# A change to a kernel

A Trainium2 kernel in raw Bass. Each change is traced through the code before it is run; then its result is given, and at the end why.

## The inputs

From the reference program:

~~~python
kernel_name = 'mk_adaln_ffn_d1_seqx_r2_6d4edf'
~~~

The reference program's inputs, by name, type and shape:

~~~text
x: float32 [2, 2048, 512]
cond_64: float32 [2, 64]
mask_BxS_bf1: bool [2, 2048]
L0_cond_g_norm: float32 [512]
L0_cond_Wq: float32 [512, 1024]
L0_cond_Wkv: float32 [512, 128]
L0_cond_q_scale: float32 [64]
L0_cond_k_scale: float32 [64]
L0_cond_null_attn_bias: float32 [16]
L0_cond_w0: float32 [1, 512]
L0_cond_b0: float32 [512]
L0_cond_g0: float32 [512]
L0_cond_w1: float32 [512, 512]
L0_cond_b1: float32 [512]
L0_cond_g1: float32 [512]
L0_cond_w2: float32 [512, 16]
L0_cond_b2: float32 [16]
L0_cond_Wout: float32 [1024, 512]
L0_cond_g_out: float32 [512]
L0_ffn_packed_weight: int32 [65536]
L0_ffn_weight_scale: float32 [1]
L0_ffn_bias: float32 [512]
~~~

## The kernel

This version passes the check below. Parts that the changes do not touch are left out, as marked.

~~~python
from contextlib import ExitStack
import concourse.bass as bass
from concourse import mybir
from concourse.alu_op_type import AluOpType as ALU
F32 = mybir.dt.float32
F16 = mybir.dt.float16
BF16 = mybir.dt.bfloat16
I32 = mybir.dt.int32
U8 = mybir.dt.uint8
ACT = mybir.ActivationFunctionType
AX = mybir.AxisListType
P = 128
B = 2
S = 2048
D = 512
H = 16
DH = 64
KC = D // P
NT = S // P
NB = S // 512
QKW = H * DH + DH
V0 = QKW + H
PROJ = V0 + DH
REST = PROJ - H * DH
VW = DH + 1
VS = 2 * DH + 1
EPS = 1e-5
WSCALE = 64.0
UNIT = 64.0
SCORE = 8.0 / UNIT ** 2
HEADROOM = 15.0
MASKED = -30000.0
LEAD = 256
TABW = LEAD + S
TW = S
NEARER = (0, 1, 5, 9)
ROUND = 1.5 * 2.0 ** 23
HALVED = 0.5 / UNIT
LEAST = (1e-12 * WSCALE * HALVED) ** 2
HP = H // 2
BLOCKS = tuple(reversed(range(NB)))
UNITS = [(i, j) for i in BLOCKS for j in range(4 * i + 4)]
NU = len(UNITS)
RING = 10
LRING = 8
WORK = 16928
OUT_AT = 4096
LATE_AT = 12288
LAG = 6
JOIN = 15
Q_BANK = (0, 2)
REST_BANK = 4
PASSES = ((0, 0), (0, 1), (1, 0))
WHOLE_KEYS = (3,)
WHOLE = tuple(k for k, (i, j) in enumerate(UNITS) if j in WHOLE_KEYS and j < 4 * i)
POOL_LOW = tuple(k for k in range(NU) if k not in WHOLE)
SUMS = 3
SUM_TILES = (range(0, 3), range(3, 6), range(6, 8))
LATE = (0, 0, 1)
NULLS = {UNITS.index((i, 4 * i + 1)): i for i in BLOCKS}
DRAINS = {UNITS.index((i, 4 * i + 1 + q)) + LAG + LATE[q] + 1: (i, q) for i in BLOCKS for q in range(3)}
STORES = {UNITS.index((i, 4 * i + 3)) + LAG + LATE[2] + 2: i for i in BLOCKS}
def unit(k):
    i, j = UNITS[k]
    return i, j, P * max(0, j - 4 * i)
def turn(i):
    return NB - 1 - i
def sum_bank(i, q):
    return 4 + (SUMS * turn(i) + q) % 4
def since(eng, semaphore, count):
    if count > 0:
        eng.wait_ge(semaphore, count)
def steps(*phases):
    for s in range(max(at + NT + max(lag for _, lag in stages) for at, stages in phases)):
        for at, stages in phases:
            for stage, lag in stages:
                t = s - at - lag
                if 0 <= t < NT:
                    stage(t, t % 2)
def build(nc, x, cond, mask, g_norm, Wq, Wkv, q_scale, k_scale, null_bias, w0, b0, g0, w1, b1, g1,
          w2, b2, Wout, g_out, packed, w_scale, f_bias, out):
    table = nc.dram_tensor("bias_table", (H, TABW), F32, kind="Internal").ap()
    with ExitStack() as ctx:
        def sb(name, shape, dt):
            return ctx.enter_context(nc.sbuf_tensor(name, shape, dt))
        def sem(name):
            return ctx.enter_context(nc.semaphore(name))
        ps = ctx.enter_context(nc.psum_tensor("ps", [P, 8, 512], F32))
# ... lines 89 to 107 left out
        null_v = sb("null_v", [P, VW], F32)
# ... lines 109 to 118 left out
        p_null = sb("p_null", [P, NT, H], F32)
        tab = sb("tab", [P, 2, TW], F32)
# ... lines 121 to 155 left out
        probs = carve(work, RING, 1024).rearrange("p r (e c) -> p r e c", e=2)
# ... lines 157 to 159 left out
        null_tmp = carve(work, 2, 8 * VW).rearrange("p u (t d) -> p u t d", t=8)
        o_part = carve(work, 8, VW)
        o_sum = carve(work, 2, 8 * DH).rearrange("p u (t d) -> p u t d", t=8)
# ... lines 163 to 174 left out
        rec = sb("rec", [P, 2, 8], F32)
# ... lines 176 to 241 left out
        M = [{n: sem(f"m{l}_{n}") for n in ("h", "q", "rstd", "g", "s", "T", "Tc", "mm")}
             for l in range(2)]
        centre, w_sums, w_centred = (sem(n) for n in ("centre", "w_sums", "w_centred"))
        bias_row, bias_most, bias_chain, bias_done, shift_mm, null_shift_ok, table_stored = (sem(n) for n in (
            "bias_row", "bias_most", "bias_chain", "bias_done", "shift_mm", "null_shift_ok", "table_stored"))
        b_proj, b_qc = [sem(f"b_proj{part}") for part in range(3)], sem("b_qc")
        b_xd, b_qd = ([sem(f"{n}{u}") for u in range(2)] for n in ("b_xd", "b_qd"))
# ... lines 249 to 252 left out
        mask_ready, mask_mm, ones_set, b_sall = (sem(n) for n in ("mask_ready", "mask_mm", "ones_set", "b_sall"))
        b_qn, b_kn, b_hi, b_khi, b_lo, b_klo, b_turned, b_cd, b_snd, b_pn = (sem(n) for n in (
            "b_qn", "b_kn", "b_hi", "b_khi", "b_lo", "b_klo", "b_turned", "b_cd", "b_snd", "b_pn"))
        tab_ld, scored, biased, expd, pv_done, summed, null_ready, o_part_in, o_added, o_rec, o_stored = (
            sem(n) for n in ("tab_ld", "scored", "biased", "expd", "pv_done", "summed", "null_ready", "o_part_in",
                             "o_added", "o_rec", "o_stored"))
        low_pool, b_vh, b_vl, b_vw = (sem(n) for n in ("low_pool", "b_vh", "b_vl", "b_vw"))
# ... lines 260 to 263 left out
        c_y1, c_y2, c_yq, c_f, c_xb, c_fin = (sem(n) for n in (
            "c_y1", "c_y2", "c_yq", "c_f", "c_xb", "c_fin"))
        CB = 2 * NU
        passed = sem("passed")
        def alone(eng):
            eng.sem_inc(passed, 1)
        SPLIT_Q = {5 + 3 * c: c for c in range(KC)}
        SPLIT_O = {6 + 3 * c: c for c in range(KC)}
        block = ctx.enter_context(nc.Block())
        @block.sync
        def _(sp):
            sp.sem_inc(tab_ld, 16)
            def bc(a):
                return a.partition_broadcast(P)
# ... lines 278 to 301 left out
            def batch(b):
                def load_x(t, u):
                    since(sp, b_xTl, NT * b + t - 1)
                    alone(sp)
                    sp.dma_start(x_in[:, u, :], x[b, t * P:(t + 1) * P, :]).then_inc(x_ld[u], 16)
                    if b == 0 and t == 7:
                        sp.wait_ge(bias_done, 1)
                        alone(sp)
                        sp.dma_start(table, bias_t).then_inc(table_stored, 16)
                def turn_x(t, u):
                    g = NT * b + t
                    sp.wait_ge(b_xTl, g + 1)
                    for n in range(3):
                        since(sp, b_proj[n], g - 1)
                    sp.dma_start_transpose(xT[:, u, :, :, :].rearrange("p a c r -> p (a c) r"),
                                           xhl[:, u, :, :].rearrange("p a n -> p (a n)")).then_inc(b_xd[u], 16)
                def turn_q(t, u):
                    g = NT * b + t
                    if t == 0 and b:
                        sp.wait_ge(c_low, NT * b)
                    elif t == 0:
                        sp.wait_ge(M[1]["mm"], NT)
                    sp.wait_ge(b_lo, g + 1)
                    sp.dma_start_transpose(qT[:, :, t * P:(t + 1) * P],
                                           qhl[:, u, :, :].rearrange("p h w -> p (h w)")).then_inc(b_qd[u], 16)
                def attend():
                    sp.wait_ge(table_stored, 16)
                    for n in range(3):
                        sp.wait_ge(b_proj[n], NT * (b + 1))
                    with sp.Fori(0, HP) as hp:
                        for i in BLOCKS:
                            k = UNITS.index((i, 4 * i + 3))
                            sp.wait_ge(biased, (b * HP + hp - 1) * NU + k + 1 + CB)
                            sp.wait_ge(tab_ld, 16 * ((b * HP + hp) * NB + turn(i)) + 16)
                            alone(sp)
                            src = bass.AP(table.tensor, hp * (2 * TABW) + 1 + P + 512 * i, [[1, P], [TABW, 2], [1, 512]])
                            sp.dma_start(tab[:, :, 512 * i:512 * i + 512], src).then_inc(tab_ld, 16)
                    sp.wait_ge(expd, (b + 1) * HP * NU)
                    alone(sp)
                def reload_x(t, u):
                    sp.wait_ge(c_xb, NT * b + t + 1)
                    alone(sp)
                    sp.dma_start(x_re[:, u, :], x[b, (NT - 1 - t) * P:(NT - t) * P, :]).then_inc(c_xr[u], 16)
                def turn_o(t, u):
                    g = NT * b + t
                    if t == 0:
                        sp.wait_ge(pv_done, (b + 1) * HP * NU + RING)
                    sp.wait_ge(c_low, g + 1)
                    sp.wait_ge(c_z, g + 1)
                    sp.dma_start_transpose(oT[:, u, :, :, :].rearrange("p a c r -> p (a c) r"),
                                           o_hl[:, u, :, :].rearrange("p a n -> p (a n)")).then_inc(c_Td[u], 16)
                def turn_y(t, u):
                    g = NT * b + t
                    sp.wait_ge(c_yq, g + 1 + 1)
                    sp.wait_ge(c_f, g + 1)
                    sp.dma_start_transpose(yT[:, u, :, :], yq[:, u, :]).then_inc(c_yTd[u], 16)
                return [(load_x, 0), (turn_q, 6), (turn_x, 1)], attend, [(turn_y, 4), (reload_x, 3), (turn_o, 0)]
            project0, attend0, output0 = batch(0)
            project1, attend1, output1 = batch(1)
            steps((0, project0))
# ... lines 362 to 366 left out
        def _(pool):
# ... lines 368 to 440 left out
            def batch(b):
                def b_power(t, u):
                    pool.wait_ge(b_ve, NT * b + t + 1)
                    pool.tensor_tensor(rstd[:, u, :], ve[:, u, :], minus_half[:, 0:1],
                                       ALU.pow).then_inc(b_rstd, 1)
                def b_klow(t, u):
                    pool.wait_ge(b_khi, NT * b + t + 1)
                    pool.tensor_tensor(khl[:, u, 2:4, :], kn[:, u, :].unsqueeze(1).to_broadcast([P, 2, DH]),
                                       khl[:, u, 0:2, :], ALU.subtract).then_inc(b_klo, 1)
                def b_low(t, u):
                    pool.wait_ge(b_hi, NT * b + t + 1)
                    pool.tensor_tensor(q_part(u, 1), qn[:, u, :].rearrange("p (g e d) -> p g e d", e=2, d=DH),
                                       q_part(u, 0), ALU.subtract).then_inc(b_lo, 1)
                def b_xlow(t, u):
                    pool.wait_ge(b_xTh, NT * b + t + 1)
                    pool.tensor_tensor(xhl[:, u, 1, :], xn[:, u, :], xhl[:, u, 0, :], ALU.subtract).then_inc(b_xTl, 1)
                project = [(b_xlow, 1), (b_low, 5), (b_power, 0), (b_klow, 4)]
                def low_part(hp, k):
                    n = (b * HP + hp) * NU + k
                    i, j, c0 = unit(k)
                    r = k % RING
                    pool.wait_ge(expd, n + 1)
                    pool.wait_ge(pv_done, n + 1 + RING - LRING)
                    pool.tensor_tensor(low[:, k % LRING, :, c0:512], probs[:, r, :, c0:512], high[:, r, :, c0:512],
                                       ALU.subtract).then_inc(low_pool, 1)
                def attend():
                    pool.wait_ge(b_pn, b + 1)
                    alone(pool)
                    with pool.Fori(0, HP) as hp:
                        for k in POOL_LOW:
                            low_part(hp, k)
                def o_lows(t, u):
                    tile = NT - 1 - t
                    pool.wait_ge(c_high, NT * b + t + 1)
                    pool.tensor_tensor(o_hl[:, u, 1, :].rearrange("p (h d) -> p h d", d=DH),
                                       o_all[:, :, tile, :],
                                       o_hl[:, u, 0, :].rearrange("p (h d) -> p h d", d=DH), ALU.subtract
                                       ).then_inc(c_low, 1)
                def c_power(t, u):
                    pool.wait_ge(c_ve, NT * b + t + 1)
                    pool.wait_ge(c_as, NT * b + t + 1)
                    pool.tensor_tensor(rstd[:, u, :], ve[:, u, :], minus_half[:, 0:1],
                                       ALU.pow).then_inc(c_rstd, 1)
                def c_resid(t, u):
                    if t == 0:
                        pool.wait_ge(pv_done, (b + 1) * HP * NU + RING)
                    pool.wait_ge(c_xr[u], 8 * (NT * b + t - u) + 16)
                    pool.wait_ge(c_fin, NT * b + t + 1)
                    pool.tensor_tensor(xb[:, u, :], x_re[:, u, :], fbias_b[:, :], ALU.add).then_inc(c_xb, 1)
                return project, attend, [(c_power, 3), (o_lows, 0), (c_resid, 5)]
# ... lines 491 to 498 left out
        def _(act):
# ... lines 500 to 550 left out
            def batch(b):
# ... lines 552 to 591 left out
                def b_keys(t, u):
                    act.wait_ge(b_turned, NT * b + t + 1 + 2)
                    act.copy(kT[:, :, t * P:(t + 1) * P], ps[:, 7, 0:2 * P].rearrange("p (a r) -> p a r", r=P)
                             ).then_inc(b_cd, 1)
                def b_vhigh(t, u):
                    g = NT * b + t
# ... lines 598 to 600 left out
                    if t in WHOLE_KEYS:
                        at = vals_w[:, WHOLE_KEYS.index(t), :]
                        act.activation(at[:, 0:DH], ps[:, 7, 2 * P:2 * P + DH], ACT.Copy, scale=mask_r[:, g:g + 1]
                                       ).then_inc(b_vw, 1)
                        act.activation(at[:, DH:VW], mask_r[:, g:g + 1], ACT.Copy, scale=WSCALE).then_inc(b_vw, 1)
                    act.activation(vals[:, t, 0:DH], ps[:, 7, 2 * P:2 * P + DH], ACT.Copy, scale=mask_r[:, g:g + 1]
                                   ).then_inc(b_vh, 1)
                project = [(b_rest, 3), (b_vhigh, 4), (b_xhigh, 1), (b_ksquare, 3), (b_square, 3), (b_keys, 5),
                           (b_high, 4), (b_rootof, 3), (b_khigh, 4)]
                def exps(hp, k):
                    n = (b * HP + hp) * NU + k
                    i, j, c0 = unit(k)
                    act.wait_ge(biased, n + 1 + CB)
                    act.activation(probs[:, k % RING, :, c0:512], probs[:, k % RING, :, c0:512], ACT.Exp
                                   ).then_inc(expd, 1)
                def null_part(hp, i):
                    m = (b * HP + hp) * NB + turn(i)
                    act.wait_ge(o_added, 3 * m + 3)
                    for t in range(8):
                        last = act.activation(null_tmp[:, i % 2, t, :], null_v[:, :], ACT.Copy,
                                              scale=p_null[:, 4 * i + t // 2, bass.ds(2 * hp + t % 2, 1)])
                    last.then_inc(null_ready, 1)
                def store_o(hp, i):
                    m = (b * HP + hp) * NB + turn(i)
                    act.wait_ge(o_rec, m + 2)
                    act.wait_ge(o_added, 3 * m + 3 + 6)
                    for t in range(8):
                        last = act.activation(o_all[:, bass.ds(2 * hp + t % 2, 1), 4 * i + t // 2, :].squeeze(1),
                                              o_sum[:, i % 2, t, :], ACT.Copy, scale=rec[:, i % 2, t:t + 1])
                    last.then_inc(o_stored, 1)
                def heads(hp, first):
                    for k in range(NU):
                        exps(hp, k)
                        if k in NULLS:
                            null_part(hp, NULLS[k])
                        if k in STORES:
                            store_o(hp, STORES[k])
                        if not first and k + NU in STORES:
                            store_o(hp - 1, STORES[k + NU])
                def attend():
                    act.wait_ge(b_sall, b + 1)
                    act.activation(p_null[:, :, :], p_null[:, :, :], ACT.Exp).then_inc(b_pn, 1)
                    heads(0, True)
                    with act.Fori(1, HP) as hp:
                        heads(hp, False)
                    store_o(HP - 1, BLOCKS[-2])
                    act.wait_ge(o_stored, (b + 1) * HP * NB + 2 - 1)
                    act.wait_ge(pv_done, (b + 1) * HP * NU + RING - (RING - 4))
                def store_last(t, u):
                    if t:
                        return
                    store_o(HP - 1, BLOCKS[-1])
                    act.wait_ge(o_stored, (b + 1) * HP * NB + 2)
                def o_highs(t, u):
                    since(act, c_Td[u], 16 * ((NT * b + t) // 2))
                    act.copy(o_hl[:, u, 0, :].rearrange("p (h d) -> p h d", d=DH),
                             o_all[:, :, NT - 1 - t, :]).then_inc(c_high, 1)
# ... lines 658 to 671 left out
        def _(dve):
# ... lines 673 to 765 left out
            def m_setup(t, u):
                if t < 4:
                    (w1_means, second_vector, lambda: (ternary_weights(), small_setup()), null_key)[t]()
# ... lines 769 to 803 left out
            def batch(b):
# ... lines 805 to 828 left out
                def b_least(t, u):
                    dve.wait_ge(b_sr, NT * b + t + 1)
                    dve.tensor_tensor(ss[:, u, :], ss[:, u, :], least[:, :], ALU.max).then_inc(b_ss, 1)
# ... lines 832 to 863 left out
                def b_values(t, u):
# ... lines 865 to 867 left out
                    dve.scalar_tensor_tensor(out=vals[:, t, VW:VS], in0=v,
                                             scalar=mask_r[:, g:g + 1],
                                             in1=vals[:, t, 0:DH], op0=ALU.mult,
                                             op1=ALU.subtract).then_inc(b_vl, 1)
                project = [(ones, 3), (b_norm, 1), (b_null, 5), (b_lengths, 4), (b_values, 4), (b_unit, 4), (b_stat, 0),
                           (b_sum, 3), (b_key, 4), (b_least, 3)]
                def bias(hp, k):
                    n = (b * HP + hp) * NU + k
                    i, j, c0 = unit(k)
                    if i == BLOCKS[0] and j in NEARER:
                        dve.wait_ge(tab_ld, 16 * ((b * HP + hp) * NB + NEARER.index(j) + 1) + 16)
                    dve.wait_ge(scored, n + 1)
                    dve.wait_ge(pv_done, n + 1)
                    x0 = 512 * i - P * j + c0
                    dve.scalar_tensor_tensor(out=probs[:, k % RING, :, c0:512],
                                             in0=ps[:, 2 * (k % 2):2 * (k % 2) + 2, c0:512], scalar=SCORE,
                                             in1=tab[:, :, x0:x0 + 512 - c0], op0=ALU.mult, op1=ALU.add
                                             ).then_inc(biased, 1)
                def drain(hp, i, q):
                    m = (b * HP + hp) * NB + turn(i)
                    if q == 2:
                        dve.wait_ge(pv_done, (b * HP + hp) * NU + UNITS.index((i, 4 * i + 3)) + 1 + RING)
                    else:
                        dve.wait_ge(summed, 2 * m + q + 1)
                    if q == 0:
                        dve.wait_ge(null_ready, m + 1)
                        dve.wait_ge(o_stored, m + 1)
                    t0, n = SUM_TILES[q].start, len(SUM_TILES[q])
                    acc = ps[:, sum_bank(i, q), 0:n * VS].rearrange("p (t d) -> p t d", d=VS)
                    part = o_part[:, t0:t0 + n, :]
                    dve.wait_ge(o_rec, m + 1)
                    dve.wait_ge(o_added, 3 * m + q + 4)
                    dve.tensor_tensor(part, acc[:, :, 0:VW], null_tmp[:, i % 2, t0:t0 + n, :], ALU.add).then_inc(o_part_in, 1)
                    dve.wait_ge(o_part_in, 3 * m + q + 1)
                    dve.tensor_tensor(o_sum[:, i % 2, t0:t0 + n, :], acc[:, :, VW:VS], part[:, :, 0:DH], ALU.add
                                      ).then_inc(o_added, 1)
                    if q == 2:
                        dve.reciprocal(rec[:, i % 2, :], o_part[:, :, DH]).then_inc(o_rec, 1)
                def heads(hp, first):
                    for k in range(NU):
                        if k in DRAINS:
                            drain(hp, *DRAINS[k])
                        if not first and k + NU in DRAINS:
                            drain(hp - 1, *DRAINS[k + NU])
                        bias(hp, k)
                def attend():
                    dve.wait_ge(null_shift_ok, 1)
                    dve.wait_ge(b_snd, NT * (b + 1) + 2)
                    dve.scalar_tensor_tensor(out=p_null[:, :, :], in0=p_null[:, :, :], scalar=SCORE,
                                             in1=null_shift[:, :].unsqueeze(1).to_broadcast([P, NT, H]),
                                             op0=ALU.mult, op1=ALU.add).then_inc(b_sall, 1)
                    for u in range(2):
                        dve.wait_ge(c_out[u], 16 * (NT // 2) * b + 16)
                    heads(0, True)
                    with dve.Fori(1, HP) as hp:
                        heads(hp, False)
                    for k in sorted(DRAINS):
                        if k >= NU:
                            drain(HP - 1, *DRAINS[k])
                def c_stat(t, u):
                    g = NT * b + t
                    dve.wait_ge(c_z, g + 1 + 2)
                    dve.bn_stats(stats[:, u, :], ps[:, 2 + u, :]).then_inc(c_st, 1)
                    dve.wait_ge(c_st, g + 1)
                    alone(dve)
                    dve.bn_aggr(mv[:, u, :], stats[:, u, :]).then_inc(c_mv, 1)
                    dve.wait_ge(c_mv, g + 1)
                    dve.tensor_scalar(ve[:, u, :], mv[:, u, 1:2], EPS * WSCALE ** 2, None, ALU.add
                                      ).then_inc(c_ve, 1)
# ... lines 937 to 982 left out
        def _(pe):
# ... lines 984 to 1034 left out
            def batch(b):
                def b_project(*columns):
                    def f(t, u):
                        g = NT * b + t
                        if g == 0:
                            pe.wait_ge(wq_low, KC)
                            pe.wait_ge(wo_low, 2 * KC)
                            pe.wait_ge(rest_done, 1)
                        pe.wait_ge(b_xd[u], 16 * (g // 2 + 1))
                        for n in columns:
                            w = (512, 512, REST)[n]
                            if n == 2:
                                since(pe, b_qc, g)
                            else:
                                pe.wait_ge(b_qn, g + 1)
                            if g == 0:
                                pe.wait_ge(*((M[0]["Tc"], NT), (M[1]["Tc"], NT), (bias_row, NT - 1))[n])
                            elif g == 1 and n < 2:
                                pe.wait_ge(M[1]["h"], NT)
                            elif t == 1 and n < 2:
                                pe.wait_ge(c_zn, NT * b + 2)
                            bank = REST_BANK if n == 2 else Q_BANK[u] + n
                            for k, (rows, cols) in enumerate(PASSES):
                                for c in range(KC):
                                    right = wq[:, cols, c, 512 * n:512 * n + w] if n < 2 else w_rest[:, cols, c, :]
                                    last = pe.matmul(ps[:, bank, 0:w], xT[:, u, rows, c, :], right,
                                                     start=k == c == 0, stop=k == len(PASSES) - 1 and c == KC - 1)
                            last.then_inc(b_proj[n], 1)
                    return f
                def b_turn_k(t, u):
                    g = NT * b + t
                    pe.wait_ge(b_klo, g + 1)
                    pe.wait_ge(b_cd, g + 1)
                    pe.wait_ge(b_vl, g + 1 + min(t + 2, NT) - t)
                    for a in range(2):
                        last = pe.matmul(ps[:, 7, a * P:(a + 1) * P],
                                         khl[:, u, 2 * a:2 * a + 2, :].rearrange("p a d -> p (a d)"),
                                         flip16[:, :], start=True, stop=True)
                    last.then_inc(b_turned, 1)
                def b_turn_v(t, u):
                    g = NT * b + t
                    pe.wait_ge(b_qc, g + 1)
                    pe.wait_ge(b_vl, g + 1)
                    since(pe, b_cd, g)
                    pe.matmul(ps[:, 7, 2 * P:2 * P + DH], flip[:, :], rest[:, u, DH + H:REST], start=True, stop=True).then_inc(b_vT, 1)
                project = [(b_project(2), 3), (b_project(1), 3), (b_turn_v, 4), (b_project(0), 3), (b_turn_k, 5)]
                def score(hp, k):
                    n = (b * HP + hp) * NU + k
                    i, j, c0 = unit(k)
                    pe.wait_ge(biased, n - 1 + CB)
                    for e in range(2):
                        pe.matmul(ps[:, 2 * (k % 2) + e, c0:512], kT[:, 0, j * P:(j + 1) * P],
                                  qT[:, 2 * hp + e, 512 * i + c0:512 * i + 512], start=True, stop=False)
                    for e in range(2):
                        last = pe.matmul(ps[:, 2 * (k % 2) + e, c0:512], kT[:, 1, j * P:(j + 1) * P],
                                         qT[:, 2 * hp + e, 512 * i + c0:512 * i + 512], start=False, stop=True)
                    last.then_inc(scored, 1)
                def weigh(hp, k, q):
                    n = (b * HP + hp) * NU + k
                    i, j, c0 = unit(k)
                    m = (b * HP + hp) * NB + turn(i)
                    tiles = [t for t in SUM_TILES[q] if t // 2 >= j - 4 * i]
                    if not tiles:
                        return
                    rings = (k % RING, k % LRING)
                    if j == 0:
                        pe.wait_ge(o_added, 3 * m + q + 3)
                    pe.wait_ge(expd, n + 1)
                    if k in WHOLE:
                        for t in tiles:
                            last = pe.matmul(
                                ps[:, sum_bank(i, q), (t % SUMS) * VS:(t % SUMS) * VS + VW],
                                probs[:, rings[0], t % 2, (t // 2) * P:(t // 2 + 1) * P],
                                vals_w[:, WHOLE_KEYS.index(j), :], start=False, stop=False, skip_group_check=True)
                        if q == 2:
                            last.then_inc(pv_done, 1)
                        return
                    for part, parts in enumerate((high, low)):
                        if part:
                            pe.wait_ge(low_pool, (b * HP + hp) * len(POOL_LOW) + POOL_LOW.index(k) + 1)
                        for t in tiles:
                            s, e = t // 2, t % 2
                            w = (VS, VW)[part]
                            last = pe.matmul(
                                ps[:, sum_bank(i, q), (t % SUMS) * VS:(t % SUMS) * VS + w],
                                parts[:, rings[part], e, s * P:(s + 1) * P], vals[:, j, 0:w],
                                start=(part == 0 and j == 0 and t % SUMS == 0),
                                stop=(part == 1 and j == 4 * i + s), skip_group_check=True)
                    if q == 2:
                        last.then_inc(pv_done, 1)
                    elif j == 4 * i + 1 + q:
                        last.then_inc(summed, 1)
                def weigh_slot(hp, s):
                    for late, qs in ((1, (2,)), (0, (0, 1))):
                        k = s - LAG - late
                        for q in qs:
                            if 0 <= k < NU:
                                weigh(hp, k, q)
                            elif k < 0 and hp:
                                weigh(hp - 1, k + NU, q)
                def attend():
                    pe.wait_ge(b_cd, NT * (b + 1) + 1)
                    pe.wait_ge(b_vl, NT * (b + 1) + 1)
                    pe.wait_ge(ones_set, b + 1)
                    pe.wait_ge(b_vw, 2 * len(WHOLE_KEYS) * (b + 1))
                    pe.wait_ge(b_pn, b + 1)
                    for u in range(2):
                        pe.wait_ge(b_qd[u], 16 * (NT // 2) * (b + 1))
                    for hp in range(HP):
                        for k in range(NU):
                            score(hp, k)
                            weigh_slot(hp, k)
                    for k in range(NU, NU + LAG + 1):
                        weigh_slot(HP - 1, k)
                def c_project(t, u):
                    g = NT * b + t
                    pe.wait_ge(c_Td[u], 16 * (g // 2 + 1))
                    pe.wait_ge(c_zn, g + 1)
                    for k, (rows, cols) in enumerate(PASSES):
                        for c in range(2 * KC):
                            last = pe.matmul(ps[:, 2 + u, :], oT[:, u, rows, c, :], wout[:, cols, c, :],
                                             start=k == c == 0, stop=k == len(PASSES) - 1 and c == 2 * KC - 1)
                    last.then_inc(c_z, 1)
                def c_ternary(t, u):
                    g = NT * b + t
# ... lines 1160 to 1173 left out
_INS = ["x", "cond_64", "mask_BxS_bf1", "L0_cond_g_norm", "L0_cond_Wq", "L0_cond_Wkv", "L0_cond_q_scale",
# ... lines 1175 to 1177 left out
def kernel(**inputs):
# ... lines 1179 to 1183 left out
    for name in _INS:
# ... lines 1185 to 1188 left out
        args.append(nc.dram_tensor(f"in_{name}", a.shape, mybir.dt.from_np(a.dtype), kind="ExternalInput").ap())
    args.append(nc.dram_tensor("out_x", (B, S, D), F32, kind="ExternalOutput").ap())
# ... lines 1191 to 1194 left out
~~~

## The check

Each version is built for the chip and then run in the instruction-level simulator with its race detector on. The run must end, and the outputs must be finite and agree with the reference within bounds. A version can fail by a data race, a semaphore race, a deadlock, NaN or inf, wrong values, a read of memory that it has not written, or a refusal by the build. The simulator fills memory that was never written with NaN and refuses most reads of bytes that still belong to an earlier tile.

## Change 1, to the kernel above

~~~diff
--- before.py
+++ after.py
@@ -38,35 +38,42 @@
 HALVED = 0.5 / UNIT
 LEAST = (1e-12 * WSCALE * HALVED) ** 2
 HP = H // 2
-BLOCKS = tuple(reversed(range(NB)))
-UNITS = [(i, j) for i in BLOCKS for j in range(4 * i + 4)]
-NU = len(UNITS)
+NU = sum(4 * i + 4 for i in range(NB))
 RING = 10
 LRING = 8
 WORK = 16928
 OUT_AT = 4096
 LATE_AT = 12288
 LAG = 6
+FIRST = 4
 JOIN = 15
 Q_BANK = (0, 2)
 REST_BANK = 4
 PASSES = ((0, 0), (0, 1), (1, 0))
 WHOLE_KEYS = (3,)
-WHOLE = tuple(k for k, (i, j) in enumerate(UNITS) if j in WHOLE_KEYS and j < 4 * i)
-POOL_LOW = tuple(k for k in range(NU) if k not in WHOLE)
 SUMS = 3
 SUM_TILES = (range(0, 3), range(3, 6), range(6, 8))
 LATE = (0, 0, 1)
-NULLS = {UNITS.index((i, 4 * i + 1)): i for i in BLOCKS}
-DRAINS = {UNITS.index((i, 4 * i + 1 + q)) + LAG + LATE[q] + 1: (i, q) for i in BLOCKS for q in range(3)}
-STORES = {UNITS.index((i, 4 * i + 3)) + LAG + LATE[2] + 2: i for i in BLOCKS}
-def unit(k):
-    i, j = UNITS[k]
-    return i, j, P * max(0, j - 4 * i)
-def turn(i):
-    return NB - 1 - i
-def sum_bank(i, q):
-    return 4 + (SUMS * turn(i) + q) % 4
+class Order:
+    def __init__(self, blocks, first_null):
+        self.blocks = tuple(blocks)
+        self.units = [(i, j) for i in self.blocks for j in range(4 * i + 4)]
+        at = self.units.index
+        self.whole = tuple(k for k, (i, j) in enumerate(self.units) if j in WHOLE_KEYS and j < 4 * i)
+        self.pool_low = tuple(k for k in range(NU) if k not in self.whole)
+        self.nulls = {at((i, 4 * i + 1)): i for i in self.blocks[1:]}
+        self.nulls[first_null] = self.blocks[0]
+        self.drains = {at((i, 4 * i + 1 + q)) + LAG + LATE[q] + 1: (i, q) for i in self.blocks for q in range(3)}
+        self.stores = {at((i, 4 * i + 3)) + LAG + LATE[2] + 2: i for i in self.blocks}
+    def unit(self, k):
+        i, j = self.units[k]
+        return i, j, P * max(0, j - 4 * i)
+    def turn(self, i):
+        return self.blocks.index(i)
+    def bank(self, i, q):
+        return 4 + (SUMS * self.turn(i) + q) % 4
+UP = Order(range(NB), 6)
+DOWN = Order(reversed(range(NB)), 4 * NB - 3)
 def since(eng, semaphore, count):
     if count > 0:
         eng.wait_ge(semaphore, count)
@@ -324,18 +331,36 @@
                     sp.wait_ge(b_lo, g + 1)
                     sp.dma_start_transpose(qT[:, :, t * P:(t + 1) * P],
                                            qhl[:, u, :, :].rearrange("p h w -> p (h w)")).then_inc(b_qd[u], 16)
+                def first_table(i):
+                    sp.wait_ge(tab_ld, 16 * (b * HP * NB + i) + 16)
+                    alone(sp)
+                    sp.dma_start(tab[:, :, 512 * i:512 * i + 512],
+                                 bass.AP(table.tensor, 1 + P + 512 * i, [[1, P], [TABW, 2], [1, 512]])).then_inc(tab_ld, 16)
+                def first_tables(t, u):
+                    if t != NT - 1:
+                        return
+                    sp.wait_ge(table_stored, 16)
+                    for u in range(2):
+                        sp.wait_ge(b_xd[u], 16 * (NT // 2) * (b + 1))
+                    sp.wait_ge(c_xb, NT * b + 2)
+                    first_table(0)
+                    first_table(1)
+                def table_piece(hp, i, last):
+                    sp.wait_ge(biased, (b * HP + hp - 1) * NU + last + 1 + CB)
+                    sp.wait_ge(tab_ld, 16 * ((b * HP + hp) * NB + DOWN.turn(i)) + 16)
+                    alone(sp)
+                    src = bass.AP(table.tensor, hp * (2 * TABW) + 1 + P + 512 * i, [[1, P], [TABW, 2], [1, 512]])
+                    sp.dma_start(tab[:, :, 512 * i:512 * i + 512], src).then_inc(tab_ld, 16)
                 def attend():
-                    sp.wait_ge(table_stored, 16)
                     for n in range(3):
                         sp.wait_ge(b_proj[n], NT * (b + 1))
-                    with sp.Fori(0, HP) as hp:
-                        for i in BLOCKS:
-                            k = UNITS.index((i, 4 * i + 3))
-                            sp.wait_ge(biased, (b * HP + hp - 1) * NU + k + 1 + CB)
-                            sp.wait_ge(tab_ld, 16 * ((b * HP + hp) * NB + turn(i)) + 16)
-                            alone(sp)
-                            src = bass.AP(table.tensor, hp * (2 * TABW) + 1 + P + 512 * i, [[1, P], [TABW, 2], [1, 512]])
-                            sp.dma_start(tab[:, :, 512 * i:512 * i + 512], src).then_inc(tab_ld, 16)
+                    first_table(2)
+                    first_table(3)
+                    for i in DOWN.blocks:
+                        table_piece(1, i, UP.units.index((NB - 1, 4 * (NB - 1 - i) + 3)))
+                    with sp.Fori(2, HP) as hp:
+                        for i in DOWN.blocks:
+                            table_piece(hp, i, DOWN.units.index((i, 4 * i + 3)))
                     sp.wait_ge(expd, (b + 1) * HP * NU)
                     alone(sp)
                 def reload_x(t, u):
@@ -355,7 +380,7 @@
                     sp.wait_ge(c_yq, g + 1 + 1)
                     sp.wait_ge(c_f, g + 1)
                     sp.dma_start_transpose(yT[:, u, :, :], yq[:, u, :]).then_inc(c_yTd[u], 16)
-                return [(load_x, 0), (turn_q, 6), (turn_x, 1)], attend, [(turn_y, 4), (reload_x, 3), (turn_o, 0)]
+                return [(load_x, 0), (turn_q, 6), (turn_x, 1), (first_tables, 3)], attend, [(turn_y, 4), (reload_x, 3), (turn_o, 0)]
             project0, attend0, output0 = batch(0)
             project1, attend1, output1 = batch(1)
             steps((0, project0))
@@ -455,10 +480,10 @@
                     pool.wait_ge(b_xTh, NT * b + t + 1)
                     pool.tensor_tensor(xhl[:, u, 1, :], xn[:, u, :], xhl[:, u, 0, :], ALU.subtract).then_inc(b_xTl, 1)
                 project = [(b_xlow, 1), (b_low, 5), (b_power, 0), (b_klow, 4)]
-                def low_part(hp, k):
+                def low_part(hp, order, k):
                     n = (b * HP + hp) * NU + k
-                    i, j, c0 = unit(k)
-                    r = k % RING
+                    i, j, c0 = order.unit(k)
+                    r = (FIRST + k) % RING
                     pool.wait_ge(expd, n + 1)
                     pool.wait_ge(pv_done, n + 1 + RING - LRING)
                     pool.tensor_tensor(low[:, k % LRING, :, c0:512], probs[:, r, :, c0:512], high[:, r, :, c0:512],
@@ -466,9 +491,12 @@
                 def attend():
                     pool.wait_ge(b_pn, b + 1)
                     alone(pool)
-                    with pool.Fori(0, HP) as hp:
-                        for k in POOL_LOW:
-                            low_part(hp, k)
+                    pool.wait_ge(b_lo, NT * (b + 1))
+                    for k in UP.pool_low:
+                        low_part(0, UP, k)
+                    with pool.Fori(1, HP) as hp:
+                        for k in DOWN.pool_low:
+                            low_part(hp, DOWN, k)
                 def o_lows(t, u):
                     tile = NT - 1 - t
                     pool.wait_ge(c_high, NT * b + t + 1)
@@ -607,49 +635,56 @@
                                    ).then_inc(b_vh, 1)
                 project = [(b_rest, 3), (b_vhigh, 4), (b_xhigh, 1), (b_ksquare, 3), (b_square, 3), (b_keys, 5),
                            (b_high, 4), (b_rootof, 3), (b_khigh, 4)]
-                def exps(hp, k):
+                def exps(hp, order, k):
                     n = (b * HP + hp) * NU + k
-                    i, j, c0 = unit(k)
+                    i, j, c0 = order.unit(k)
+                    r = (FIRST + k) % RING
                     act.wait_ge(biased, n + 1 + CB)
-                    act.activation(probs[:, k % RING, :, c0:512], probs[:, k % RING, :, c0:512], ACT.Exp
-                                   ).then_inc(expd, 1)
-                def null_part(hp, i):
-                    m = (b * HP + hp) * NB + turn(i)
+                    act.activation(probs[:, r, :, c0:512], probs[:, r, :, c0:512], ACT.Exp).then_inc(expd, 1)
+                def null_part(hp, order, i):
+                    turn = order.turn(i)
+                    m = (b * HP + hp) * NB + turn
                     act.wait_ge(o_added, 3 * m + 3)
+                    if order is UP and turn == 0:
+                        act.wait_ge(b_pn, b + 1)
+                        for u in range(2):
+                            act.wait_ge(b_qd[u], 16 * (NT // 2) * (b + 1))
                     for t in range(8):
-                        last = act.activation(null_tmp[:, i % 2, t, :], null_v[:, :], ACT.Copy,
+                        last = act.activation(null_tmp[:, turn % 2, t, :], null_v[:, :], ACT.Copy,
                                               scale=p_null[:, 4 * i + t // 2, bass.ds(2 * hp + t % 2, 1)])
                     last.then_inc(null_ready, 1)
-                def store_o(hp, i):
-                    m = (b * HP + hp) * NB + turn(i)
+                def store_o(hp, order, i):
+                    turn = order.turn(i)
+                    m = (b * HP + hp) * NB + turn
                     act.wait_ge(o_rec, m + 2)
                     act.wait_ge(o_added, 3 * m + 3 + 6)
                     for t in range(8):
                         last = act.activation(o_all[:, bass.ds(2 * hp + t % 2, 1), 4 * i + t // 2, :].squeeze(1),
-                                              o_sum[:, i % 2, t, :], ACT.Copy, scale=rec[:, i % 2, t:t + 1])
+                                              o_sum[:, turn % 2, t, :], ACT.Copy, scale=rec[:, turn % 2, t:t + 1])
                     last.then_inc(o_stored, 1)
-                def heads(hp, first):
+                def heads(hp, order, behind):
                     for k in range(NU):
-                        exps(hp, k)
-                        if k in NULLS:
-                            null_part(hp, NULLS[k])
-                        if k in STORES:
-                            store_o(hp, STORES[k])
-                        if not first and k + NU in STORES:
-                            store_o(hp - 1, STORES[k + NU])
+                        exps(hp, order, k)
+                        if k in order.nulls:
+                            null_part(hp, order, order.nulls[k])
+                        if k in order.stores:
+                            store_o(hp, order, order.stores[k])
+                        if behind and k + NU in behind.stores:
+                            store_o(hp - 1, behind, behind.stores[k + NU])
                 def attend():
                     act.wait_ge(b_sall, b + 1)
                     act.activation(p_null[:, :, :], p_null[:, :, :], ACT.Exp).then_inc(b_pn, 1)
-                    heads(0, True)
-                    with act.Fori(1, HP) as hp:
-                        heads(hp, False)
-                    store_o(HP - 1, BLOCKS[-2])
+                    heads(0, UP, None)
+                    heads(1, DOWN, UP)
+                    with act.Fori(2, HP) as hp:
+                        heads(hp, DOWN, DOWN)
+                    store_o(HP - 1, DOWN, DOWN.blocks[-2])
                     act.wait_ge(o_stored, (b + 1) * HP * NB + 2 - 1)
                     act.wait_ge(pv_done, (b + 1) * HP * NU + RING - (RING - 4))
                 def store_last(t, u):
                     if t:
                         return
-                    store_o(HP - 1, BLOCKS[-1])
+                    store_o(HP - 1, DOWN, DOWN.blocks[-1])
                     act.wait_ge(o_stored, (b + 1) * HP * NB + 2)
                 def o_highs(t, u):
                     since(act, c_Td[u], 16 * ((NT * b + t) // 2))
@@ -871,45 +906,51 @@
                                              op1=ALU.subtract).then_inc(b_vl, 1)
                 project = [(ones, 3), (b_norm, 1), (b_null, 5), (b_lengths, 4), (b_values, 4), (b_unit, 4), (b_stat, 0),
                            (b_sum, 3), (b_key, 4), (b_least, 3)]
-                def bias(hp, k):
+                def bias(hp, order, k):
                     n = (b * HP + hp) * NU + k
-                    i, j, c0 = unit(k)
-                    if i == BLOCKS[0] and j in NEARER:
-                        dve.wait_ge(tab_ld, 16 * ((b * HP + hp) * NB + NEARER.index(j) + 1) + 16)
+                    i, j, c0 = order.unit(k)
+                    before = (b * HP + hp) * NB
+                    if order is UP and j == 0:
+                        dve.wait_ge(tab_ld, 16 * (before + i + 1) + 16)
+                    elif order is DOWN and i == NB - 1 and j in NEARER:
+                        dve.wait_ge(tab_ld, 16 * (before + NEARER.index(j) + 1) + 16)
+                    if order is UP and FIRST + k == RING:
+                        dve.wait_ge(b_turned, NT * (b + 1) + 2)
                     dve.wait_ge(scored, n + 1)
                     dve.wait_ge(pv_done, n + 1)
                     x0 = 512 * i - P * j + c0
-                    dve.scalar_tensor_tensor(out=probs[:, k % RING, :, c0:512],
+                    dve.scalar_tensor_tensor(out=probs[:, (FIRST + k) % RING, :, c0:512],
                                              in0=ps[:, 2 * (k % 2):2 * (k % 2) + 2, c0:512], scalar=SCORE,
                                              in1=tab[:, :, x0:x0 + 512 - c0], op0=ALU.mult, op1=ALU.add
                                              ).then_inc(biased, 1)
-                def drain(hp, i, q):
-                    m = (b * HP + hp) * NB + turn(i)
+                def drain(hp, order, i, q):
+                    turn = order.turn(i)
+                    m = (b * HP + hp) * NB + turn
                     if q == 2:
-                        dve.wait_ge(pv_done, (b * HP + hp) * NU + UNITS.index((i, 4 * i + 3)) + 1 + RING)
+                        dve.wait_ge(pv_done, (b * HP + hp) * NU + order.units.index((i, 4 * i + 3)) + 1 + RING)
                     else:
                         dve.wait_ge(summed, 2 * m + q + 1)
                     if q == 0:
                         dve.wait_ge(null_ready, m + 1)
                         dve.wait_ge(o_stored, m + 1)
                     t0, n = SUM_TILES[q].start, len(SUM_TILES[q])
-                    acc = ps[:, sum_bank(i, q), 0:n * VS].rearrange("p (t d) -> p t d", d=VS)
+                    acc = ps[:, order.bank(i, q), 0:n * VS].rearrange("p (t d) -> p t d", d=VS)
                     part = o_part[:, t0:t0 + n, :]
                     dve.wait_ge(o_rec, m + 1)
                     dve.wait_ge(o_added, 3 * m + q + 4)
-                    dve.tensor_tensor(part, acc[:, :, 0:VW], null_tmp[:, i % 2, t0:t0 + n, :], ALU.add).then_inc(o_part_in, 1)
+                    dve.tensor_tensor(part, acc[:, :, 0:VW], null_tmp[:, turn % 2, t0:t0 + n, :], ALU.add).then_inc(o_part_in, 1)
                     dve.wait_ge(o_part_in, 3 * m + q + 1)
-                    dve.tensor_tensor(o_sum[:, i % 2, t0:t0 + n, :], acc[:, :, VW:VS], part[:, :, 0:DH], ALU.add
+                    dve.tensor_tensor(o_sum[:, turn % 2, t0:t0 + n, :], acc[:, :, VW:VS], part[:, :, 0:DH], ALU.add
                                       ).then_inc(o_added, 1)
                     if q == 2:
-                        dve.reciprocal(rec[:, i % 2, :], o_part[:, :, DH]).then_inc(o_rec, 1)
-                def heads(hp, first):
+                        dve.reciprocal(rec[:, turn % 2, :], o_part[:, :, DH]).then_inc(o_rec, 1)
+                def heads(hp, order, behind):
                     for k in range(NU):
-                        if k in DRAINS:
-                            drain(hp, *DRAINS[k])
-                        if not first and k + NU in DRAINS:
-                            drain(hp - 1, *DRAINS[k + NU])
-                        bias(hp, k)
+                        if k in order.drains:
+                            drain(hp, order, *order.drains[k])
+                        if behind and k + NU in behind.drains:
+                            drain(hp - 1, behind, *behind.drains[k + NU])
+                        bias(hp, order, k)
                 def attend():
                     dve.wait_ge(null_shift_ok, 1)
                     dve.wait_ge(b_snd, NT * (b + 1) + 2)
@@ -918,12 +959,13 @@
                                              op0=ALU.mult, op1=ALU.add).then_inc(b_sall, 1)
                     for u in range(2):
                         dve.wait_ge(c_out[u], 16 * (NT // 2) * b + 16)
-                    heads(0, True)
-                    with dve.Fori(1, HP) as hp:
-                        heads(hp, False)
-                    for k in sorted(DRAINS):
+                    heads(0, UP, None)
+                    heads(1, DOWN, UP)
+                    with dve.Fori(2, HP) as hp:
+                        heads(hp, DOWN, DOWN)
+                    for k in sorted(DOWN.drains):
                         if k >= NU:
-                            drain(HP - 1, *DRAINS[k])
+                            drain(HP - 1, DOWN, *DOWN.drains[k])
                 def c_stat(t, u):
                     g = NT * b + t
                     dve.wait_ge(c_z, g + 1 + 2)
@@ -1071,16 +1113,33 @@
                                          khl[:, u, 2 * a:2 * a + 2, :].rearrange("p a d -> p (a d)"),
                                          flip16[:, :], start=True, stop=True)
                     last.then_inc(b_turned, 1)
+                def b_turn_keys(t, u):
+                    if t < NT - 1:
+                        b_turn_k(t, u)
                 def b_turn_v(t, u):
                     g = NT * b + t
                     pe.wait_ge(b_qc, g + 1)
                     pe.wait_ge(b_vl, g + 1)
                     since(pe, b_cd, g)
                     pe.matmul(ps[:, 7, 2 * P:2 * P + DH], flip[:, :], rest[:, u, DH + H:REST], start=True, stop=True).then_inc(b_vT, 1)
-                project = [(b_project(2), 3), (b_project(1), 3), (b_turn_v, 4), (b_project(0), 3), (b_turn_k, 5)]
-                def score(hp, k):
+                project = [(b_project(2), 3), (b_project(1), 3), (b_turn_v, 4), (b_project(0), 3), (b_turn_keys, 5)]
+                def ready(k):
+                    i, j, c0 = UP.unit(k)
+                    if k < 2:
+                        pe.wait_ge(b_qn, NT * (b + 1) + 1 + k)
+                    if j == 0:
+                        pe.wait_ge(b_cd, NT * b + 4 * i + 4 + 1)
+                        pe.wait_ge(b_vl, NT * b + 4 * i + 4 + 1)
+                        for u in range(2):
+                            pe.wait_ge(b_qd[u], 16 * (NT // 2 * b + 2 * i + 2))
+                    if k == 0:
+                        pe.wait_ge(ones_set, b + 1)
+                        pe.wait_ge(b_vw, 2 * len(WHOLE_KEYS) * (b + 1))
+                def score(hp, order, k):
                     n = (b * HP + hp) * NU + k
-                    i, j, c0 = unit(k)
+                    i, j, c0 = order.unit(k)
+                    if order is UP:
+                        ready(k)
                     pe.wait_ge(biased, n - 1 + CB)
                     for e in range(2):
                         pe.matmul(ps[:, 2 * (k % 2) + e, c0:512], kT[:, 0, j * P:(j + 1) * P],
@@ -1089,21 +1148,21 @@
                         last = pe.matmul(ps[:, 2 * (k % 2) + e, c0:512], kT[:, 1, j * P:(j + 1) * P],
                                          qT[:, 2 * hp + e, 512 * i + c0:512 * i + 512], start=False, stop=True)
                     last.then_inc(scored, 1)
-                def weigh(hp, k, q):
+                def weigh(hp, order, k, q):
                     n = (b * HP + hp) * NU + k
-                    i, j, c0 = unit(k)
-                    m = (b * HP + hp) * NB + turn(i)
+                    i, j, c0 = order.unit(k)
+                    m = (b * HP + hp) * NB + order.turn(i)
                     tiles = [t for t in SUM_TILES[q] if t // 2 >= j - 4 * i]
                     if not tiles:
                         return
-                    rings = (k % RING, k % LRING)
+                    rings = ((FIRST + k) % RING, k % LRING)
                     if j == 0:
                         pe.wait_ge(o_added, 3 * m + q + 3)
                     pe.wait_ge(expd, n + 1)
-                    if k in WHOLE:
+                    if k in order.whole:
                         for t in tiles:
                             last = pe.matmul(
-                                ps[:, sum_bank(i, q), (t % SUMS) * VS:(t % SUMS) * VS + VW],
+                                ps[:, order.bank(i, q), (t % SUMS) * VS:(t % SUMS) * VS + VW],
                                 probs[:, rings[0], t % 2, (t // 2) * P:(t // 2 + 1) * P],
                                 vals_w[:, WHOLE_KEYS.index(j), :], start=False, stop=False, skip_group_check=True)
                         if q == 2:
@@ -1111,12 +1170,12 @@
                         return
                     for part, parts in enumerate((high, low)):
                         if part:
-                            pe.wait_ge(low_pool, (b * HP + hp) * len(POOL_LOW) + POOL_LOW.index(k) + 1)
+                            pe.wait_ge(low_pool, (b * HP + hp) * len(order.pool_low) + order.pool_low.index(k) + 1)
                         for t in tiles:
                             s, e = t // 2, t % 2
                             w = (VS, VW)[part]
                             last = pe.matmul(
-                                ps[:, sum_bank(i, q), (t % SUMS) * VS:(t % SUMS) * VS + w],
+                                ps[:, order.bank(i, q), (t % SUMS) * VS:(t % SUMS) * VS + w],
                                 parts[:, rings[part], e, s * P:(s + 1) * P], vals[:, j, 0:w],
                                 start=(part == 0 and j == 0 and t % SUMS == 0),
                                 stop=(part == 1 and j == 4 * i + s), skip_group_check=True)
@@ -1124,28 +1183,24 @@
                         last.then_inc(pv_done, 1)
                     elif j == 4 * i + 1 + q:
                         last.then_inc(summed, 1)
-                def weigh_slot(hp, s):
+                def weigh_slot(hp, order, behind, s):
                     for late, qs in ((1, (2,)), (0, (0, 1))):
                         k = s - LAG - late
                         for q in qs:
                             if 0 <= k < NU:
-                                weigh(hp, k, q)
-                            elif k < 0 and hp:
-                                weigh(hp - 1, k + NU, q)
+                                weigh(hp, order, k, q)
+                            elif k < 0 and behind:
+                                weigh(hp - 1, behind, k + NU, q)
                 def attend():
-                    pe.wait_ge(b_cd, NT * (b + 1) + 1)
-                    pe.wait_ge(b_vl, NT * (b + 1) + 1)
-                    pe.wait_ge(ones_set, b + 1)
-                    pe.wait_ge(b_vw, 2 * len(WHOLE_KEYS) * (b + 1))
-                    pe.wait_ge(b_pn, b + 1)
-                    for u in range(2):
-                        pe.wait_ge(b_qd[u], 16 * (NT // 2) * (b + 1))
                     for hp in range(HP):
+                        order, behind = ((UP, None), (DOWN, UP), (DOWN, DOWN))[min(hp, 2)]
                         for k in range(NU):
-                            score(hp, k)
-                            weigh_slot(hp, k)
+                            score(hp, order, k)
+                            if hp == 0 and k == 1:
+                                b_turn_k(NT - 1, (NT - 1) % 2)
+                            weigh_slot(hp, order, behind, k)
                     for k in range(NU, NU + LAG + 1):
-                        weigh_slot(HP - 1, k)
+                        weigh_slot(HP - 1, DOWN, None, k)
                 def c_project(t, u):
                     g = NT * b + t
                     pe.wait_ge(c_Td[u], 16 * (g // 2 + 1))
~~~

### Trace

1. The hunks, in diff order.
- Constants: `UNITS`, `turn`, `unit`, `sum_bank` become `Order`, with `UP` and `DOWN`. `FIRST = 4` is new.
- SP: table pieces 0 and 1 load in `first_tables` during projection, pieces 2 and 3 in `attend`. `table_piece` serves head pairs 1 to 7. Touches `tab`, `tab_ld`.
- Pool: `low_part` takes an order, the `probs` slot becomes `(FIRST + k) % RING`, and a `b_lo` wait is added.
- ACT: `exps`, `null_part`, `store_o` take an order. `null_tmp`, `o_sum`, `rec` are indexed by `turn % 2`, and `b_pn`, `b_qd` waits are added.
- DVE: `bias` has new `tab_ld` and `b_turned` waits; drains follow an order.
- PE: key turn 15 moves behind score 1. `ready` replaces the waits at the head of `attend`, and the PE wait on `b_pn` is gone.

2. Order tables. `UP.units` puts block 0 at k=0..3, block 1 at 4..11, block 2 at 12..23, block 3 at 24..39. NU is 4+8+12+16=40.
- UP nulls: 6, 9, 21, 37. UP drains: 8, 9, 11; 16, 17, 19; 28, 29, 31; 44, 45, 47. UP stores: 12, 20, 32, 48.
- DOWN nulls: 13, 25, 33, 37. DOWN drains: 20, 21, 23; 32, 33, 35; 40, 41, 43; 44, 45, 47. DOWN stores: 24, 36, 44, 48. These are the old tables.
- In head pair 1, UP leftovers drain at 4, 5, 7 and store at 8, before DOWN's first drain at 20. The order of m stays monotone.

3. Does the parity change break buffer reuse? m is 4·head+turn, so `turn % 2` equals m % 2 in both orders. `null_part` waits `3 * m + 3`. With six increments of offset, this means the drains of m-2 are done. The same offset makes `3 * m + q + 4` cover the earlier add's read of `o_part`, and `o_rec, m + 1` covers the reciprocal's. `o_stored, m + 1` covers the store of m-2. The indices agree with the counts.

4. Accumulator banks. UP turns use 4,5,6; 7,4,5; 6,7,4; 5,6,7, then DOWN starts at 4,5,6. Tile index 3m+q reuses the bank of 3m+q-4, and `o_added, 3 * m + q + 3` demands 3m+q-3 drains. That is exactly the previous user.

5. Can the short block 0 deadlock?
- PE slot 10 weighs k=4; q1 needs one drain. DVE makes it at k=8, before bias 8. It needs `summed` 1, given by weigh(1,q0) in slot 7, and `null_ready`, given by ACT at k=6.
- Slot 11, q2 needs two drains: DVE k=8 and 9. Slot 18 (block 2) needs three and four: DVE 11 and 16. Slot 30 needs six and seven: DVE 19 and 28.
- Slot 46 needs nine and ten: DVE 31 and 44. Score s needs biases only through s-2, so each drain is reachable. `drain` q2 at 11 needs weigh(3,q2), issued in slot 10. No cycle.

6. Key turn 15 moved. ACT's `b_keys(15)` now waits on PE after scores 0 and 1. Those need `b_qn` through tile 15, keys and values through tile 3, and `b_qd` for tiles 0..3. The ACT stages behind them have lag at most 4 or are `b_keys` of tiles 0..3, so they precede `b_keys(15)` at step 20. PE does not need an `exps` before the turn. Score 0 wants `biased` 79 and score 1 wants 80, met by the CB offset. No cycle.

7. Bank 7 during that turn. `b_turn_k(15)` waits `b_vl` at NT·b+17, all values, and `b_cd` at NT·b+16, fourteen keys and the one after. `b_keys(15)` reads bank 7; the first accumulation there is weigh(4,q0) in slot 10, after `expd`. ACT is strict FIFO by the Trainium skill (PSUM page), and that `exps` follows `b_keys(15)`. Ordered.

8. Scores over projection banks. Score 0 writes banks 0 and 1, last used by tile 14; `NT * (b + 1) + 1` with an offset of 2 means tile 14 is done. Score 1 writes 2 and 3, and its wait means tile 15. Accumulation in bank 4 follows `b_turn_v(15)`, which waits `b_qc`.

9. Partial waits on `b_qd[u]`: can increments of tile t+2 fill the count for tile t? The Trainium skill (DMA page) warns that two DMAs sharing one semaphore can do so. The transposes for t and t+2 read the same `qhl[:, u]`. The t+2 DMA waits `b_lo`, hence the rewriting of `qhl[:, u]`, which must itself follow the older DMA's read. The wait inside `b_high` is left out. `16 * (NT // 2 * b + 2 * i + 2)` counts the right number of tiles per u: 2 for block 0, 8 for block 3.

10. Table coverage. `bias` reads columns 512i-128j to +512.
- UP block i needs pieces 0..i; `16 * (before + i + 1) + 16` gives them, and each load waits for its predecessor.
- `table_piece(1, i, ...)` waits for UP units 27, 31, 35, 39. Piece 3 (1536 on) is last read at (3,3), since j=3 starts at 1152 and ends at 1664, while j=4 ends at 1536. Piece 2 ends at j=7, piece 1 at j=11, piece 0 at j=15. All match.
- At head pair 2 the wait is the DOWN unit that ends each block, at or beyond the last reader.
- At b=1 the first load waits 16·32+16, the total of batch 0.

11. Memory under `tab` early. Pieces 0 and 1 now load before `b_proj` is complete. The waits are `table_stored`, all `b_xd` and `c_xb` at NT·b+2, which is all residual additions of the earlier batch. Whether anything shares bytes with `tab` lies in left-out lines; no printed line shows a clash.

12. Rotated `probs` slots. k=0..5 use 4..9; k=6 takes slot 0 after `b_turned` for all keys. By PE order this also follows all of PE's `xT` and `rest` reads. k=10 returns to slot 4, and `pv_done, n + 1` means unit n-10 is done. 40 is a multiple of 10, so heads join cleanly. Pool, ACT, DVE and PE all use the same expression.

13. End of attention: ACT goes on at `pv_done` ... + 4, so by that wait alone k=34..39 may be unfinished. They formerly sat in slots 4..9 and now sit in 8, 9, 0, 1, 2, 3. Does `o_highs` write `o_hl` there? Its carve is left out. `OUT_AT = 4096` is where slot 4 starts, and batch 1's projection overlaps the output. `low` after ten slots starts at 10240, and its slots 0 and 1 end at 12288, equal to `LATE_AT`. Those hold k=32 and 33, which that wait covers, and `k % LRING` is unchanged. `turn_o` and `c_resid` wait for the full `pv_done`. The reading consistent with the constants is safe, though not proven.

14. Pool's `low` and ACT's `null_tmp` over late projection data. `b_lo` for all tiles precedes `low`, and `b_qd` for all tiles precedes the first `null_tmp` write. `low_pool` counts stay at 37 per head in both orders, as three whole units are skipped in each (7, 15, 27 in UP). `p_null` is read after `b_pn`. The removed PE wait on `b_pn` guarded no PE operand; DVE and ACT wait for `null_ready` and `b_pn` themselves.

15. Weighing. Counts, banks, parities and table pieces close on printed lines. The riskiest new access is the rotated ring's last slots against the early output writes, closed by `act.wait_ge(pv_done, ...)` with `o_hl` outside the slots of k=34 to 39. The early `tab` loads come next, covered by the `b_xd` and `c_xb` waits. The forecast is a pass, with the left-out carves as the remaining doubt.

Verdict before the run: it passes the check (chance of passing: 77 in 100).

### Result

The version passed the check. It also gave the right result on a Trainium2 chip.

## Why change 1 passed

A near version failed with a data race:

~~~text
RaceCondition: Single-core race (core 0)
READ(p_null) without proper synchronization with prior op WRITE(p_null) which is Activation instruction #259, but this READ is only synchronized with Activation instructions through #257.
Prior Instruction I-3155 : ACT Activation wait:S[b_sall]>=1 out=[dt.float32@p_null_set:[[256, 128], [1, 256]]] in=[dt.float32@p_null_set:[[256, 128], [1, 256]], 0, 1, 0] func=ActivationFunctionType.Exp  update:S[b_pn]++1
[cut]
~~~

From that version to this one:

~~~diff
--- before.py
+++ after.py
@@ -492,4 +492,5 @@
                     pool.wait_ge(b_pn, b + 1)
                     alone(pool)
+                    pool.wait_ge(b_lo, NT * (b + 1))
                     for k in UP.pool_low:
                         low_part(0, UP, k)
@@ -646,4 +647,5 @@
                     act.wait_ge(o_added, 3 * m + 3)
                     if order is UP and turn == 0:
+                        act.wait_ge(b_pn, b + 1)
                         for u in range(2):
                             act.wait_ge(b_qd[u], 16 * (NT // 2) * (b + 1))
~~~

The place that could most easily break is the first `null_part` of head pair 0. `p_null` is written by `act.activation(p_null[:, :, :], p_null[:, :, :], ACT.Exp).then_inc(b_pn, 1)` and then read as `scale=p_null[...]` by later activations on the same engine. In the passing version `null_part` waits `act.wait_ge(b_pn, b + 1)` when `order is UP and turn == 0`, so the read starts only after the write has signalled.

The near version lacked that line. Its message names the pair: the prior write is the `ACT.Exp` with `update:S[b_pn]++1`, instruction #259, and the read is synchronized only through #257. The message decides the rule: issue order on ACT did not count as an order between this write and read. The Trainium skill (vector engine page) also reports a same-engine stale read for a ScalarE accumulator output used as the next op's `scale`; this exact pair was not run on a chip.

Before the change PE waited `pe.wait_ge(b_pn, b + 1)` ahead of every score. ACT's `exps` waits on `biased`, which follows `scored`, so ACT learned of its own write through PE and DVE. The change removes that PE wait, and the new ACT wait replaces the chain. Which fault the added `b_lo` wait prevents is not shown by this message.

The trace in hindsight. The forecast was right. Step 14 names the decisive line: `p_null` is read after `b_pn`. Its treatment is thin, since "guarded no PE operand" is true but omits that the PE wait carried ACT's own write back to ACT through `scored` and `biased`. Step 15 ranked the `probs` ring as riskiest; the near version broke at `p_null`. Step 5 holds: the wait asks for 3m+q-3 drains, which gives three and four in slot 18 (m=2), six and seven in slot 30 (m=3), and nine and ten in slot 46, where head pair 1 starts (m=4). Step 13 is false in saying that `low` slots 0 and 1 end at 12288: if `low` starts at 10240, eight slots of 1024 would end at 18432, past `WORK = 16928`. With 16-bit entries a slot takes 512, so slots 0 to 3 end at 12288; they hold k=32 to 35, and the early wait does not cover 34 and 35. Steps 11 and 13 rested on left-out carves; the pass settles them for the simulator and that chip run.

To carry over. When a change removes a wait on one engine, trace which other engines relied on it through later semaphores, including the engine that made the write and reads it back.
